# A change to a kernel

A Trainium2 kernel in raw Bass. Each change is traced through the code before it is run; then its result is given, and at the end why.

## The inputs

From the reference program:

~~~python
kernel_name = 'mk_lm_tower_d1_tok_ids768_r4_e3adf7'
~~~

The reference program's inputs, by name, type and shape:

~~~text
x: int32 [32, 128]
itok_BS_0_4999: int32 [32, 128]
mask_BS_i0_1: int32 [32, 128]
pos_BS: int32 [32, 128]
L0_tok_word_table: float32 [30522, 192]
L0_tok_domain_table: float32 [1250, 128]
L0_tok_pos_table: float32 [128, 192]
L0_tok_type_table: float32 [2, 192]
L0_tok_proj_w: float32 [192, 128]
L0_tok_proj_b: float32 [192]
L0_tok_ln_gamma: float32 [192]
L0_tok_ln_beta: float32 [192]
L0_attn_Wqr: float32 [192, 192]
L0_attn_Wqi: float32 [192, 192]
L0_attn_Wkr: float32 [192, 192]
L0_attn_Wki: float32 [192, 192]
L0_attn_Wv: float32 [192, 192]
L0_ffn_ln1_w: float32 [192]
L0_ffn_ln1_b: float32 [192]
L0_ffn_ln2_w: float32 [192]
L0_ffn_ln2_b: float32 [192]
L0_ffn_attn_qkv_w: float32 [192, 576]
L0_ffn_attn_qkv_b: float32 [576]
L0_ffn_attn_proj_w: float32 [192, 192]
L0_ffn_attn_proj_b: float32 [192]
L0_ffn_w_g: float32 [192, 8]
L0_ffn_exp_fc_w: float32 [8, 192, 768]
L0_ffn_exp_fc_b: float32 [8, 1, 768]
L0_ffn_exp_proj_w: float32 [8, 768, 192]
L0_ffn_exp_proj_b: float32 [8, 1, 192]
~~~

## The kernel

This version passes the check below. Parts that the changes do not touch are left out, as marked.

~~~python
from contextlib import ExitStack
import concourse.bass as bass
from concourse import mybir
F32 = mybir.dt.float32
F32R = mybir.dt.float32r
BF16 = mybir.dt.bfloat16
I32 = mybir.dt.int32
U32 = mybir.dt.uint32
ALU = mybir.AluOpType
ACT = mybir.ActivationFunctionType
AX = mybir.AxisListType
SEQS, SEQ, HID = 32, 128, 192
REST = HID - 128
TOKENS = SEQS * SEQ
HEADS, HEAD_DIM = 12, 16
GROUP = 4
GROUPS = SEQS // GROUP
BLOCKS = 3
JOBS = GROUP * BLOCKS
EXPERTS, TOPK, FF = 8, 2, 768
FF_CHUNKS = FF // 128
CAP = (TOPK * 5 * TOKENS) // (4 * EXPERTS)
CAP += CAP % 2
SLOTS = EXPERTS * CAP
CAP_TILES = CAP // 128
CHUNKS = [(0, 4), (4, 4), (8, 2)]
# ... lines 27 to 56 left out
class Phase:
# ... lines 58 to 65 left out
        self.pv_done = sem(f"{name}_pv_done")
# ... lines 67 to 70 left out
        self.step = {}
        self.sem, self.name = sem, name
    def named(self, what):
        if what not in self.step:
            self.step[what] = self.sem(f"{self.name}_{what}")
# ... lines 76 to 101 left out
def tower_kernel(nc, ids, kinds, word_table, domain_table, pos_table, kind_rows, domain_w, mag_qk, mag_v,
                 causal_qk, causal_qk_b, causal_v, ln_cols, rows, out_w, gate_w, fc_w, fc_b, pj_w, pj_b, out):
    ctx = ExitStack()
    with ctx:
        def sb(name, shape, dt=F32):
            return ctx.enter_context(nc.sbuf_tensor(name, shape, dt))
        def pb(name, shape):
# ... lines 109 to 116 stand in the diff
        resid = sb("resid", [128, SEQS, HID])
        xin = sb("xin", [128, SEQS, HID])
        logits = sb("logits", [128, SEQS, EXPERTS])
        ident = sb("ident", [128, 128])
        causal = sb("causal", [128, 128])
        zeros = sb("zeros", [128, HID])
# ... lines 123 to 125 left out
        w_hi = sb("w_hi", [128, 2, 3, 384], F32R)
        w_lo = sb("w_lo", [128, 2, 3, 384], F32R)
# ... lines 128 to 133 left out
        q_hi = sb("q_hi", [128, BLOCKS, GROUP, 128], F32R)
        q_lo = sb("q_lo", [128, BLOCKS, GROUP, 128], F32R)
        k_hi = sb("k_hi", [128, BLOCKS, GROUP, 2, 128], F32R)
        k_lo = sb("k_lo", [128, BLOCKS, GROUP, 2, 128], F32R)
# ... lines 138 to 140 left out
        vals = sb("vals", [128, GROUP, HEADS, 32])
# ... lines 142 to 151 left out
        work = sb("work", [128, 4096])
# ... lines 153 to 168 left out
        kind_hot = z_t[0:3, 1, :]
        gate_t = work[0:EXPERTS, 1536:2048]
        ctxn_t = work[:, 2048:2304].rearrange("p (c t) -> p c t", c=2)
        out_b = work[:, 2304:2304 + HID]
# ... lines 173 to 182 stand in the diff
        choice = sb("choice", [128, TOPK, SEQS])
        hot = scratch[:, 2, :].bitcast(BF16).rearrange("p (t e) -> p t e", e=EXPERTS)
        rank_e = work[:, 768:1280].rearrange("p (t e) -> p t e", e=EXPERTS)
# ... lines 186 to 193 stand in the diff
        mag = Phase(sem, "mag", front_fills_magnitude, back_turns, prep_fills_embedding, 2)
        cau = Phase(sem, "cau", front_fills_causal, back_fills_causal, prep_fills, 1)
        ring_full = [sem(f"ring_full{i}") for i in range(RING)]
        ring_free = [sem(f"ring_free{i}") for i in range(RING)]
        last = GROUPS - 1
# ... lines 199 to 216 left out
        zero_filled = sem("zero_filled")
# ... lines 218 to 224 left out
        z_kept = sem("z_kept")
        z_used = sem("z_used")
        raw = probs[:, :, :, :].rearrange("p j h k -> p (j h k)")
        def raw_weights(m):
# ... lines 229 to 235 stand in the diff
        hidden = raw.rearrange("p (u f t) -> p u f t", u=2, f=FF_CHUNKS)
# ... lines 237 to 252 stand in the diff
        fc_high = sem("fc_high")
        pj_loaded = [sem(f"pj_loaded{u}") for u in range(2)]
# ... lines 255 to 261 stand in the diff
        ex_high = sem("ex_high")
        FC_RING = 3
        fc_full = [sem(f"fc_full{i}") for i in range(FC_RING)]
        gelu_done = [sem(f"gelu_done{i}") for i in range(FC_RING)]
        y_full = [sem(f"y_full{i}") for i in range(2)]
        y_free = [sem(f"y_free{i}") for i in range(2)]
        y_stored = [sem(f"y_stored{i}") for i in range(OUT_RING)]
        rows_taken = [sem(f"rows_taken{i}") for i in range(TAKE_RING)]
# ... lines 270 to 275 stand in the diff
        @blk.sync
        def _(sp):
            n = 0
            def load(dst, src, done=const_loaded):
                sp.dma_start(dst, src).then_inc(done, 16)
# ... lines 281 to 292 left out
            for w_src, v_src, done, after in ((mag_qk, mag_v, mag_w_loaded, None),
# ... lines 294 to 296 left out
                if after is not None:
                    sp.wait_ge(mag.named("kinds_done"), GROUPS)
                load(raw_qk[:, 0, :, :], w_src[0:128, :, :], done)
                load(raw_qk[0:REST, 1, :, :], w_src[128:HID, :, :], done)
                load(raw_qk[REST:128, 1, :, :], w_src[128:HID, :, :], done)
                load(raw_v[:, 0, :], v_src[0:128, :], done)
                load(raw_v[0:REST, 1, :], v_src[128:HID, :], done)
# ... lines 304 to 318 stand in the diff
                    sp.wait_ge(raw_split, e + 1)
                    for dst, rows_ in ((raw_fc[:, 0, :], slice(0, 128)), (raw_fc[0:REST, 1, :], slice(128, HID)),
# ... lines 321 to 340 stand in the diff
            gp.memset(zeros[:, :], 0.0).then_inc(const_made, 1)
            gp.memset(half[:, :], -0.5)
            gp.memset(kind_hot[:, :], 1.0)
            gp.memset(ident[:, :], 0.0)
            gp.memset(causal[:, :], 0.0)
            gp.iota(kind_sc[:, 0:1], pattern=[[0, 1]], base=-1, channel_multiplier=2,
                    allow_small_or_imprecise_dtypes=True)
            gp.iota(kind_sc[:, 1:2], pattern=[[0, 1]], base=1, channel_multiplier=-1,
                    allow_small_or_imprecise_dtypes=True)
# ... lines 350 to 357 stand in the diff
                             pattern=[[-1, 128]], channel_multiplier=1)
            gp.affine_select(out=below[:, :], in_=below[:, :], compare_op=ALU.is_gt, fill=0.0, base=0,
                             pattern=[[1, 128]], channel_multiplier=-1)
            gp.affine_select(out=causal[:, :], in_=causal[:, :], compare_op=ALU.is_ge, fill=MASKED, base=0,
                             pattern=[[-1, 128]], channel_multiplier=1)
            gp.memset(vals[:, :, :, HEAD_DIM:HEAD_DIM + 1], 1.0).then_inc(ident_ready, 1)
            pool.wait_ge(const_loaded, CONST)
            def power(n, src, dst, eps, p, name, base):
                k = p.named(name + "_eps")
                gp.tensor_scalar(dst, src, eps, None, ALU.add).then_inc(k, 1)
                pool.wait_ge(k, n + 1)
                gp.tensor_tensor(dst, dst, half[:, 0:dst.shape[1]], ALU.pow).then_inc(p.named(name), 1)
            def gathers(g):
                pool.wait_ge(mag.named("emb_affine0"), g + 1)
                gp.tensor_copy(id_now[:, :, :], id_all[:, :, bass.ds(GROUP * g, GROUP)]).then_inc(id_copied, 1)
                pool.wait_ge(id_copied, g + 1)
                apart(pool)
                for table, dst, done, i in ((domain_table, got_dom, dom_got, 1), (word_table, got_word, word_got, 0),
                                            (pos_table, got_pos, pos_got, 2)):
                    for s in range(GROUP):
                        gp.indirect_dma_start(dst[:, s, :], None, table[:, :],
                                              bass.IndirectOffsetOnAxis(id_now[:, i, s:s + 1], 0)
                                              ).then_inc(done, 16)
            def embedding_norms(g):
# ... lines 382 to 385 left out
                apart(pool)
                power(g, moments[:, :, 1], rstd[:, 1, :], LN_EPS, mag, "x_rstd", 0)
            def negate_max_roots(g):
                for s in range(GROUP):
                    pool.wait_ge(mag.named("max_root_done"), GROUP * g + s + 1)
# ... lines 391 to 424 stand in the diff
                apart(pool)
                power(n, moments[:, :, 1], rstd[:, 0, :], LN_EPS, cau, "first_rstd", 0)
                k = cau.named("second_var")
                pool.wait_ge(cau.named("first_rstd"), n + 1)
                gp.tensor_tensor(rstd[:, 2, :], moments[:, :, 1], rstd[:, 0, :], ALU.mult).then_inc(k, 1)
                pool.wait_ge(k, 2 * n + 1)
                gp.tensor_tensor(rstd[:, 3, :], rstd[:, 2, :], rstd[:, 0, :], ALU.mult).then_inc(k, 1)
# ... lines 432 to 434 left out
            def negate_max(g):
                for s in range(GROUP):
                    pool.wait_ge(cau.scores_free, 2 * (JOBS * g + 3 * s + 3) + 2)
                    apart(pool)
                    gp.tensor_scalar(neg_max[:, s, :], row_max[:, s, :], -0.25, None,
                                     ALU.mult).then_inc(cau.neg_max_done, 1)
            def z_scale(g, s):
                n = GROUP * g + s
                pool.wait_ge(cau.named("z_moments"), n + 1)
                apart(pool)
                power(n, z_moments[:, 1:2], rstd[:, 4, 0:1], LN_EPS, cau, "z_rstd", 0)
            def keep_z(g, s):
                n = GROUP * g + s
                pool.wait_ge(z_ready, n + 1)
                gp.tensor_copy(xin[:, n, :], z[:, s % 2, :]).then_inc(z_kept, 1)
# ... lines 450 to 464 left out
            with pool.Fori(1, GROUPS - 1, 1) as g:
                one_pass(mag_loop, g)
            one_pass(mag_last, GROUPS - 1)
            one_pass(bridge, 0)
            with pool.Fori(1, GROUPS - 1, 1) as g:
# ... lines 470 to 478 stand in the diff
                pe.sem_inc(ring_free[i], 1)
            for p in (mag, cau):
                pe.sem_inc(p.scores_free, 2)
                pe.sem_inc(p.pv_done, 2)
                pe.sem_inc(p.ctx_copied, 1)
            def transpose(dst, src, n=128):
                return pe.transpose(dst, src, ident[0:n, 0:n])
            def split_product(dst, x, w_cols, v):
                pairs = ((x[0], w_cols[0]), (x[0], w_cols[1]), (x[1], w_cols[0]), (x[2], w_cols[2]),
# ... lines 488 to 496 left out
            def fill(p, g, f, place, d):
                i, n = place
                kind, s = f
# ... lines 500 to 507 left out
                elif kind == "proj":
# ... lines 509 to 511 left out
                    col = slice(128 * b, 128 * b + 128)
# ... lines 513 to 581 left out
            def values_product(p, gb, j, d):
# ... lines 583 to 591 left out
                last.then_inc(p.pv_done, 1)
# ... lines 593 to 603 left out
            pe.wait_ge(const_loaded, CONST)
# ... lines 605 to 612 left out
            with pe.Fori(1, GROUPS - 1, 1) as g:
                one_pass(cau_loop, g)
            one_pass(cau_last, GROUPS - 1)
            one_pass(tail, GROUPS)
            pe.wait_ge(hot_ready, 1)
# ... lines 618 to 623 stand in the diff
                pe.sem_inc(pj_used[i], 1)
            for i in range(FC_RING):
                pe.sem_inc(gelu_done[i], 1)
            for c in range(3):
# ... lines 628 to 634 stand in the diff
                    transpose(ps_x[i][:, 0:128], slot_x[c][:, t - t0, 0:128])
# ... lines 636 to 642 stand in the diff
                for t in (t0 + nt - 2, t0 + nt - 1):
                    pe.wait_ge(ex_turn_free[t % 2], e * (CAP_TILES // 2) + t // 2 + 2)
                tok = slice(0, 128 * nt)
                for f_ in range(FF_CHUNKS):
# ... lines 647 to 656 stand in the diff
                if c == 0:
                    pe.wait_ge(pj_loaded[u], 16 * r + 16)
                for i in range(FC_RING):
                    pe.wait_ge(gelu_done[i], e * 6 + 2 * c + 3)
                for t in range(t0, t0 + nt):
                    i, n = t % 2, e * (CAP_TILES // 2) + t // 2
                    pe.wait_ge(y_free[i], n + 1)
                    tok = slice(128 * (t - t0), 128 * (t - t0) + 128)
                    for f_ in range(FF_CHUNKS):
# ... lines 666 to 685 stand in the diff
            def split_weights_high(loaded, done, m):
                act.wait_ge(loaded, 6 * 16)
                raw_qk, raw_v = raw_weights(m)
                sc.activation(w_hi[:, :, 0:m, :], raw_qk, ACT.Copy).then_inc(done, 1)
                sc.activation(v_hi[:, :, :], raw_v, ACT.Copy).then_inc(done, 1)
            def fill(p, f, place, d):
                i, n = place
                kind, s = f
                src = ps_ring[:, i, :]
# ... lines 695 to 698 left out
                if kind == "xT":
                    two = slice(256 * s, 256 * s + 256)
                    by_chunk = src.rearrange("p (s c t) -> p c s t", s=2, c=2)
                    if p is mag:
                        sc.activation(x_hi[:, :, two].rearrange("p c (s t) -> p c s t", s=2), by_chunk,
                                      ACT.Copy).then_inc(p.high_done, 1)
# ... lines 705 to 713 left out
                elif kind == "proj":
# ... lines 715 to 719 left out
                    if p is mag:
                        sc.activation(dst, view, ACT.Copy).then_inc(p.high_done, 1)
# ... lines 722 to 766 left out
            def copy_ctx(p, gb, s):
                act.wait_ge(p.pv_done, JOBS * gb + 3 * s + 3 + 2)
                sc.activation(ctx_t[:, :, :], ps_ctx[:, 0:384].rearrange("p (b q) -> p b q", b=3),
                              ACT.Copy).then_inc(p.ctx_copied, 1)
# ... lines 771 to 795 left out
            act.wait_ge(const_loaded, CONST)
# ... lines 797 to 803 left out
            with act.Fori(1, GROUPS - 1, 1) as g:
                one_pass(cau_loop, g)
            one_pass(cau_last, GROUPS - 1)
# ... lines 807 to 817 stand in the diff
                    i, n = t % 2, e * (CAP_TILES // 2) + t // 2
                    act.wait_ge(ex_turn_full[i], n + 1)
                    if t > 0:
                        act.wait_ge(ex_turn_free[(t - 1) % 2], e * (CAP_TILES // 2) + (t - 1) // 2 + 2)
                    else:
                        act.wait_ge(ex_turn_free[1], e * (CAP_TILES // 2) + 1)
                    sc.activation(x_full[:, 0, 0:128], ps_x[i][:, 0:128], ACT.Identity, bias=ln_c[:, 6:7],
                                  scale=ln_c[:, 4:5])
                    sc.activation(x_full[:, 1, 0:128], ps_x[i][:, 128:256], ACT.Identity, bias=ln_c[:, 7:8],
                                  scale=ln_c[:, 5:6]).then_inc(ex_whole, 1)
            def gelus(e, c):
                nt = CHUNKS[c][1]
                for f_ in range(FF_CHUNKS):
                    i = f_ % FC_RING
                    act.wait_ge(fc_full[i], e * 6 + 2 * c + f_ // FC_RING + 1)
# ... lines 833 to 848 stand in the diff
            f = lambda a: a.bitcast(F32)
            def split_weights_low(loaded, high, done, m):
                dve.wait_ge(loaded, 6 * 16)
                dve.wait_ge(high, 2)
                raw_qk, raw_v = raw_weights(m)
                ve.tensor_tensor(w_lo[:, :, 0:m, :], raw_qk, f(w_hi[:, :, 0:m, :]),
                                 ALU.subtract).then_inc(done, 1)
                ve.tensor_tensor(v_lo[:, :, :], raw_v, f(v_hi[:, :, :]), ALU.subtract).then_inc(done, 1)
            def negate_imaginary_keys():
                for w in (w_hi, w_lo):
                    v = w[:, :, 2, :].rearrange("p c (h x) -> p c h x", x=32)[:, :, :, 0:HEAD_DIM]
                    ve.tensor_scalar(v, f(v), -1.0, None, ALU.mult).then_inc(mag_w_split, 1)
            def fill(p, g, fl, place):
                i, n = place
                kind, s = fl
                src = ps_ring[:, i, :]
# ... lines 865 to 867 left out
                if kind == "xT":
                    dve.wait_ge(p.high_done, high_count(p, g + 1 if kind == "xT" else g, fl))
                    if p is mag:
# ... lines 871 to 874 left out
                        ve.tensor_tensor(halves(x_hi[hl, 1, two]), by_chunk[hl, 1, :, :],
                                         halves(f(x_hi[hl, 1, two])), ALU.subtract).then_inc(free, 1)
                    else:
# ... lines 878 to 880 left out
                        ve.tensor_tensor(x_hi[hl, 1, two], x_full[hl, 1, :], f(x_hi[hl, 1, two]),
                                         ALU.subtract).then_inc(free, 1)
                elif kind == "proj":
                    dve.wait_ge(p.high_done, high_count(p, g + 1 if kind == "xT" else g, fl))
# ... lines 885 to 951 left out
            def high_count(p, g, fl):
                kind, s = fl
# ... lines 954 to 1005 left out
            def embedding_step(g, slot, places):
                tiles = resid[:, bass.ds(GROUP * g, GROUP), :]
# ... lines 1008 to 1022 left out
                elif slot in (16, 17):
                    i_row, op, src = ((0, ALU.mult, got_word[:, :, :]), (1, ALU.add, tiles))[slot - 16]
# ... lines 1025 to 1040 left out
            def causal_input_step(g, slot):
# ... lines 1042 to 1045 left out
                elif slot == 18:
# ... lines 1047 to 1054 left out
                    tiles = bass.ds(GROUP * g, GROUP)
                    ve.tensor_tensor(resid[:, tiles, :], resid[:, tiles, :], xin[:, tiles, :], ALU.add)
                elif slot == 20:
                    dve.wait_ge(cau.named("second_rstd"), g + 1)
                    for s in range(GROUP):
# ... lines 1060 to 1062 left out
                        ve.tensor_scalar(xn[:, s, 128:256].rearrange("p (c d) -> p c d", c=2),
                                         dup_view(xin[:, t, 128:HID]), r, None, ALU.mult).then_inc(cau.x_ready, 1)
# ... lines 1065 to 1081 left out
            def step(ins):
                count[0] += 1
                ins.then_inc(route, 1)
                dve.wait_ge(route, count[0])
            def route_tokens():
# ... lines 1087 to 1091 left out
                for t in range(SEQS):
                    last = ve.max_index(best_at[:, t, :], best[:, t, :], logits[:, t, :])
                step(last)
                ve.tensor_tensor(gap[:, 0, :], best[:, :, 1], best[:, :, 0], ALU.subtract).then_inc(gap_ready, 1)
# ... lines 1096 to 1102 stand in the diff
                dve.wait_ge(hot_ready, 1)
                total = ps_scores[:, 1, :].rearrange("p (t e) -> p t e", e=EXPERTS)
                for e in range(EXPERTS):
                    last = ve.tensor_tensor_scan(rank_e[:, :, e], one_f[:, :], total[:, :, e], 0.0,
# ... lines 1107 to 1112 left out
                ranks = rank[:, :, :].rearrange("p k t -> p (k t)")
                keeps = keep[:, :, :].rearrange("p k t -> p (k t)")
                step(ve.tensor_reduce(ranks, rank_e[:, :, :], AX.X, ALU.add))
                step(ve.tensor_scalar(keeps, ranks, float(CAP), None, ALU.is_lt))
                step(ve.tensor_scalar(slot_f[:, 0, :], keeps, -float(SLOTS), float(SLOTS), ALU.mult, ALU.add))
# ... lines 1118 to 1128 stand in the diff
                step(ve.tensor_tensor(weight[:, 1, :], gap[:, 1, :], weight[:, 0, :], ALU.mult))
# ... lines 1130 to 1141 stand in the diff
                    for t in range(t0, t0 + nt):
                        tok = slice(128 * (t - t0), 128 * (t - t0) + 128)
                        dve.wait_ge(ex_whole, e * CAP_TILES + t + 1)
                        ve.tensor_copy(x_hi[:, :, tok], x_full[:, :, 0:128]).then_inc(ex_high, 1)
                        dve.wait_ge(ex_high, e * CAP_TILES + t + 1)
                        ve.tensor_tensor(x_lo[:, tok], x_full[:, 0, 0:128], f(x_hi[:, 0, tok]), ALU.subtract)
                        ve.tensor_tensor(x_hi[hl, 1, tok], x_full[hl, 1, 0:128], f(x_hi[hl, 1, tok]),
                                         ALU.subtract).then_inc(ex_turn_free[t % 2], 1)
                def add_bias(e, c):
                    t0, nt = CHUNKS[c]
                    for t in range(t0, t0 + nt):
                        i, n = t % 2, e * (CAP_TILES // 2) + t // 2
                        dve.wait_ge(y_full[i], n + 1)
                        o = t % OUT_RING
                        if not (isinstance(e, int) and t < OUT_RING):
# ... lines 1157 to 1187 stand in the diff
            dve.sem_inc(z_kept, 2)
            dve.wait_ge(ident_ready, 1)
            dve.wait_ge(const_loaded, CONST)
            split_weights_low(mag_w_loaded, mag_w_high, mag_w_split, 3)
# ... lines 1192 to 1199 left out
            dve.wait_ge(mag.ctx_done, SEQS)
# ... lines 1201 to 1208 left out
def kernel(**inputs):
# ... lines 1210 to 1226 left out
    chunks = lambda a: np.stack([a[0:128], np.concatenate([a[128:], a[128:]])], axis=1)
# ... lines 1228 to 1258 left out
~~~

## The check

Each version is built for the chip and then run in the instruction-level simulator with its race detector on. The run must end, and the outputs must be finite and agree with the reference within bounds. A version can fail by a data race, a semaphore race, a deadlock, NaN or inf, wrong values, a read of memory that it has not written, or a refusal by the build. The simulator fills memory that was never written with NaN and refuses most reads of bytes that still belong to an earlier tile. The race detector takes semaphore waits and drains, with what follows from them, as order. Queue order serves between TensorE's matmuls and transposes, except in the row-tile case below; on another engine it does not order a compute instruction's write after an earlier compute instruction's read, whatever the distance. It also counts as data races, when nothing orders them, two engines on one PSUM bank and 32-partition quadrant, reads included; two matmuls from different row tiles of one tiling mode into one bank and quadrant; and two Pool instructions in which different Q7 cores both read or both write the same 16 partitions, the cores being counted from each operand's start partition. A wait on an engine's compute instruction covers its earlier compute instructions. Most reads of SBUF or PSUM bytes last written under another tensor's name are refused, padding included.

## Change 1, to the kernel above

~~~diff
--- before.py
+++ after.py
@@ -109,8 +109,8 @@
             return ctx.enter_context(nc.psum_tensor(name, shape, F32))
         def sem(name):
             return ctx.enter_context(nc.semaphore(name))
-        slot_in = nc.dram_tensor("slot_in", [SLOTS, HID], F32, kind="Internal").ap()
-        slot_out = nc.dram_tensor("slot_out", [SLOTS, HID], F32, kind="Internal").ap()
+        token_in = nc.dram_tensor("token_in", [TOKENS, 256], F32, kind="Internal").ap()
+        token_out = nc.dram_tensor("token_out", [TOPK * TOKENS, HID], F32, kind="Internal").ap()
         ps_scores = pb("ps_scores", [128, 4, 512])
         ps_ctx = pb("ps_ctx", [128, 512])
         ps_ring = pb("ps_ring", [128, RING, 512])
@@ -173,10 +173,11 @@
         x_full = sb("x_full", [128, 2, 256])
         z_stats = sb("z_stats", [128, 6])
         z_moments = sb("z_moments", [128, 2])
-        number_e = sb("number_e", [128, EXPERTS])
+        number = work[:, 3840:3968]
         below = sb("below", [128, 128], BF16)
         ones_b = sb("ones_b", [128, 128], BF16)
         one_f = sb("one_f", [128, TOPK * SEQS])
+        token_no = work[:, 1472:1536]
         scratch = work[:, 0:1536].rearrange("p (a n) -> p a n", n=256)
         best = scratch[:, 0, :].rearrange("p (t e) -> p t e", e=8)
         best_at = scratch[:, 1, :].bitcast(U32).rearrange("p (t e) -> p t e", e=8)
@@ -186,8 +187,18 @@
         rank = sb("rank", [128, TOPK, SEQS])
         keep = sb("keep", [128, TOPK, SEQS])
         slot_f = work[:, 1280:1472].rearrange("p (a n) -> p a n", a=3)
-        put_at = sb("put_at", [128, TOPK * SEQS], I32)
-        take_at = sb("take_at", [128, TOPK * SEQS], I32)
+        at_i = scratch[:, 0, :].bitcast(I32).rearrange("p (a n) -> p a n", a=4)
+        at_f = scratch[:, 1, :].rearrange("p (a n) -> p a n", a=4)
+        LOW, HIGH = 128, SLOTS // 128
+        PAIRS_AT_ONCE, HOT_RING = 4, 3
+        low_hot = q_hi[:, :, :, :].rearrange("p b s k -> p (b s k)").rearrange(
+            "p (r c n) -> p r c n", r=HOT_RING, c=PAIRS_AT_ONCE)
+        high_hot = q_lo[:, :, :, :].rearrange("p b s k -> p (b s k)")[:, 0:HOT_RING * PAIRS_AT_ONCE * HIGH].rearrange(
+            "p (r c n) -> p r c n", r=HOT_RING, c=PAIRS_AT_ONCE)
+        slots_now = sb("slots_now", [128, 2, 2, CAP_TILES], I32)
+        of_slot = scratch[:, 2, 0:240].rearrange("p (a n) -> p a n", a=3)
+        slot_src = sb("slot_src", [128, HIGH], I32)
+        slot_dst = sb("slot_dst", [128, HIGH], I32)
         weight = sb("weight", [128, TOPK, SEQS])
         gap = sb("gap", [128, 3, SEQS])
         fc_bias = sb("fc_bias", [128, EXPERTS, FF_CHUNKS])
@@ -229,7 +240,9 @@
             place, n = (raw, 3 * 768) if m == 3 else (work, 2 * 768)
             return (place[:, 0:n].rearrange("p (c m n) -> p c m n", c=2, m=m),
                     place[:, n:n + 2 * HID].rearrange("p (c n) -> p c n", c=2))
-        raw_fc = work[:, 0:2 * FF].rearrange("p (c n) -> p c n", c=2)
+        raw_fc = vals[:, :, :, :].rearrange("p s h d -> p (s h d)").rearrange("p (c n) -> p c n", c=2)
+        fc_hi = k_hi[:, :, :, :, :].rearrange("p b s m k -> p (b s m k)").rearrange("p (u c n) -> p u c n", u=2, c=2)
+        fc_lo = k_lo[:, :, :, :, :].rearrange("p b s m k -> p (b s m k)").rearrange("p (u c n) -> p u c n", u=2, c=2)
         pj_w_sb = work[:, 2 * FF:2 * FF + 2 * FF_CHUNKS * HID].rearrange("p (u c n) -> p u c n", u=2, c=FF_CHUNKS)
         pj_bias = got[:, 0:EXPERTS * HID].rearrange("p (e n) -> p e n", e=EXPERTS)
         slot_x = [square[:, i, :, :, :].rearrange("p h m k -> p h (m k)") for i in range(2)] + [xn[:, 0:2, :]]
@@ -237,16 +250,21 @@
         OUT_RING = 5
         slot_y = z_t[:, :, :].rearrange("p c t -> p (c t)")[:, 0:OUT_RING * HID].rearrange(
             "p (t d) -> p t d", t=OUT_RING)
-        TAKE_RING = 16
-        taken = raw.rearrange("p (r k d) -> p r k d", r=TAKE_RING, k=TOPK)
+        TAKE_TILES, TAKE_RING = 4, 4
+        taken = raw.rearrange("p (r k t d) -> p r k t d", r=TAKE_RING, k=TOPK, t=TAKE_TILES)
         ps_x = [ps_ring[:, 2, :], ps_ctx[:, :]]
         route = sem("route")
         hot_ready = sem("hot_ready")
         ranked = sem("ranked")
         gap_ready = sem("gap_ready")
         gap_exp = sem("gap_exp")
-        put_ready = sem("put_ready")
-        slots_put = sem("slots_put")
+        hots_made = sem("hots_made")
+        hots_used = sem("hots_used")
+        mapped = sem("mapped")
+        map_ready = sem("map_ready")
+        rows_stored = sem("rows_stored")
+        number_made = sem("number_made")
+        slots_copied = sem("slots_copied")
         bias_loaded = sem("bias_loaded")
         raw_loaded = sem("raw_loaded")
         raw_split = sem("raw_split")
@@ -255,7 +273,6 @@
         pj_used = [sem(f"pj_used{u}") for u in range(2)]
         x_loaded = [sem(f"x_loaded{c}") for c in range(3)]
         x_turned = [sem(f"x_turned{c}") for c in range(3)]
-        fc_used = sem("fc_used")
         ex_turn_full = [sem(f"ex_turn_full{i}") for i in range(2)]
         ex_turn_free = [sem(f"ex_turn_free{i}") for i in range(2)]
         ex_whole = sem("ex_whole")
@@ -270,6 +287,8 @@
         first_added = sem("first_added")
         token_done = sem("token_done")
         out_stored = sem("out_stored")
+        CONST = 14 * 16
+        ZERO_FILLS = TOPK * TOKENS // 1024
         blk = ctx.enter_context(nc.Block())
         def apart(eng):
             eng.sem_inc(wait_ended, 1)
@@ -304,15 +323,21 @@
                 load(raw_v[REST:128, 1, :], v_src[128:HID, :], done)
                 if after is None:
                     sp.wait_ge(const_made, 1)
-                    for t in range(SLOTS // 1280):
-                        sp.dma_start(slot_in[1280 * t:1280 * (t + 1), :].rearrange("(k p) d -> p k d", p=128),
-                                     zeros[:, :].unsqueeze(1).to_broadcast([128, 10, HID])
+                    for t in range(ZERO_FILLS):
+                        sp.dma_start(token_out[1024 * t:1024 * (t + 1), :].rearrange("(k p) d -> p k d", p=128),
+                                     zeros[:, :].unsqueeze(1).to_broadcast([128, 8, HID])
                                      ).then_inc(zero_filled, 16)
             sp.dma_start(fc_bias[:, :, :], fc_b).then_inc(bias_loaded, 16)
             sp.wait_ge(mag.named("emb_affine0"), GROUPS + 1)
             for e in range(EXPERTS):
                 sp.dma_start(pj_bias[:, e, :], pj_b[e:e + 1, :].to_broadcast([128, HID])).then_inc(bias_loaded, 16)
-            sp.wait_ge(slots_put, 16 * TOPK * SEQS)
+            with sp.Fori(0, GROUPS, 1) as g:
+                sp.wait_ge(z_kept, GROUP * g + GROUP + 2)
+                rows_ = token_in[bass.ds(GROUP * 128 * g, GROUP * 128), :].rearrange("(t p) d -> p t d", p=128)
+                tiles = xin[:, bass.ds(GROUP * g, GROUP), :]
+                sp.dma_start(rows_[:, :, 0:HID], tiles).then_inc(rows_stored, 16)
+                sp.dma_start(rows_[:, :, HID:256], tiles[:, :, 128:HID]).then_inc(rows_stored, 16)
+            sp.wait_ge(cau.pv_done, JOBS * GROUPS + 2)
             with sp.Fori(0, EXPERTS // 2, 1) as r:
                 for u in range(2):
                     e = r * 2 + u
@@ -321,20 +346,20 @@
                                        (raw_fc[REST:128, 1, :], slice(128, HID))):
                         sp.dma_start(dst, fc_w[bass.ds(e, 1), rows_, :].rearrange("e p n -> p (e n)")
                                      ).then_inc(raw_loaded, 16)
+                    sp.wait_ge(hot_ready, 1)
                     sp.wait_ge(pj_used[u], r + 1)
                     sp.dma_start(pj_w_sb[:, u, :, :], pj_w[bass.ds(e, 1), :, :].rearrange(
                         "e (c p) n -> p (e c) n", p=128)).then_inc(pj_loaded[u], 16)
-                    for c, (t0, nt) in enumerate(CHUNKS):
-                        sp.wait_ge(x_turned[c], e + 1)
-                        src = slot_in[bass.ds(e * CAP + t0 * 128, nt * 128), :].rearrange("(t p) d -> p t d", p=128)
-                        sp.dma_start(slot_x[c][:, :, 0:HID], src).then_inc(x_loaded[c], 16)
-                        sp.dma_start(slot_x[c][:, :, HID:256], src[:, :, 128:HID]).then_inc(x_loaded[c], 16)
-            for t in range(0, SEQS, 4):
-                sp.wait_ge(token_done, t + 4)
-                sp.dma_start(out[t:t + 4].rearrange("t p d -> p t d"), resid[:, t:t + 4, :]).then_inc(out_stored, 16)
-            sp.wait_ge(out_stored, 16 * (SEQS // 4))
-            sp.wait_ge(zero_filled, 16 * (SLOTS // 1280))
-        CONST = 14 * 16
+            for i in range(OUT_RING):
+                sp.wait_ge(y_stored[i], 16 * EXPERTS * CAP_TILES // OUT_RING)
+            for q in range(SEQS // TAKE_TILES):
+                o = q % TAKE_RING
+                if q >= TAKE_RING:
+                    sp.wait_ge(token_done, TAKE_TILES * (q - TAKE_RING + 1))
+                for k in range(TOPK):
+                    row = k * TOKENS + 128 * TAKE_TILES * q
+                    sp.dma_start(taken[:, o, k, :, :], token_out[row:row + 128 * TAKE_TILES, :].rearrange(
+                        "(t p) d -> p t d", p=128)).then_inc(rows_taken[o], 16)
         @blk.gpsimd
         def _(pool):
             gp = nc.gpsimd
@@ -350,8 +375,6 @@
             gp.memset(below[:, :], 1.0)
             gp.memset(ones_b[:, :], 1.0)
             gp.memset(one_f[:, :], 1.0)
-            gp.iota(number_e[:, :], pattern=[[1, EXPERTS]], base=0, channel_multiplier=0,
-                    allow_small_or_imprecise_dtypes=True)
             gp.memset(vals[:, :, :, :], 0.0).then_inc(const_made, 1)
             pool.wait_ge(const_made, 2)
             gp.affine_select(out=ident[:, :], in_=ident[:, :], compare_op=ALU.not_equal, fill=1.0, base=0,
@@ -391,34 +414,46 @@
                     apart(pool)
                     gp.tensor_scalar(neg_max[:, s, :], row_root[:, s, :], -1.0, None,
                                      ALU.mult).then_inc(mag.neg_max_done, 1)
-            def put_tokens():
-                pool.wait_ge(put_ready, 1)
-                pool.wait_ge(zero_filled, 16 * (SLOTS // 1280))
-                pool.wait_ge(z_kept, SEQS + 2)
-                for k in range(TOPK):
-                    for t in range(SEQS):
-                        c = k * SEQS + t
-                        gp.indirect_dma_start(slot_in[:, :], bass.IndirectOffsetOnAxis(put_at[:, c:c + 1], 0),
-                                              xin[:, t, :], None, bounds_check=SLOTS - 1, oob_is_err=False
-                                              ).then_inc(slots_put, 16)
-            def store_slots():
-                with pool.Fori(0, EXPERTS, 1) as e:
+            def take_row(u, t):
+                c, (t0, nt) = next((c, at) for c, at in enumerate(CHUNKS) if at[0] <= t < sum(at))
+                gp.indirect_dma_start(slot_x[c][:, t - t0, :], None, token_in[:, :],
+                                      bass.IndirectOffsetOnAxis(slots_now[:, u, 0, t:t + 1], 0)
+                                      ).then_inc(x_loaded[c], 16)
+            def put_row(e, u, t):
+                pool.wait_ge(y_free[t % 2], e * (CAP_TILES // 2) + t // 2 + 2)
+                apart(pool)
+                gp.indirect_dma_start(token_out[:, :], bass.IndirectOffsetOnAxis(slots_now[:, u, 1, t:t + 1], 0),
+                                      slot_y[:, t % OUT_RING, :], None, bounds_check=TOPK * TOKENS - 1,
+                                      oob_is_err=False).then_inc(y_stored[t % OUT_RING], 16)
+            def slots_at_hand(e, u):
+                tiles = bass.ds(e * CAP_TILES, CAP_TILES)
+                gp.tensor_copy(slots_now[:, u, 0, :], slot_src[:, tiles]).then_inc(slots_copied, 1)
+                gp.tensor_copy(slots_now[:, u, 1, :], slot_dst[:, tiles]).then_inc(slots_copied, 1)
+                pool.wait_ge(slots_copied, e * 2 + 2)
+                apart(pool)
+            def move_rows():
+                pool.wait_ge(map_ready, 2)
+                slots_at_hand(0, 0)
+                pool.wait_ge(rows_stored, 2 * 16 * GROUPS)
+                for t in range(CAP_TILES):
+                    take_row(0, t)
+                pool.wait_ge(zero_filled, 16 * ZERO_FILLS)
+                def expert(e, u, more):
+                    if more:
+                        slots_at_hand(e + 1, 1 - u)
                     for t in range(CAP_TILES):
-                        i = t % 2
-                        pool.wait_ge(y_free[i], e * (CAP_TILES // 2) + t // 2 + 2)
-                        gp.dma_start(slot_out[bass.ds(e * CAP + 128 * t, 128), :], slot_y[:, t % OUT_RING, :]
-                                     ).then_inc(y_stored[t % OUT_RING], 16)
-            def take_rows():
-                for i in range(OUT_RING):
-                    pool.wait_ge(y_stored[i], 16 * EXPERTS * CAP_TILES // OUT_RING)
-                for t in range(SEQS):
-                    if t >= TAKE_RING:
-                        pool.wait_ge(token_done, t - TAKE_RING + 1)
-                    for k in range(TOPK):
-                        c = k * SEQS + t
-                        gp.indirect_dma_start(taken[:, t % TAKE_RING, k, :], None, slot_out[:, :],
-                                              bass.IndirectOffsetOnAxis(take_at[:, c:c + 1], 0)
-                                              ).then_inc(rows_taken[t % TAKE_RING], 16)
+                        for c, (t0, nt) in enumerate(CHUNKS):
+                            if more and t == t0:
+                                pool.wait_ge(x_turned[c], e + 2)
+                                apart(pool)
+                        if more:
+                            take_row(1 - u, t)
+                        put_row(e, u, t)
+                with pool.Fori(0, EXPERTS // 2 - 1, 1) as r:
+                    expert(r * 2, 0, True)
+                    expert(r * 2 + 1, 1, True)
+                expert(EXPERTS - 2, 0, True)
+                expert(EXPERTS - 1, 1, False)
             def layer_norm_scales(g):
                 n = g
                 pool.wait_ge(cau.named("moments"), n + 1)
@@ -470,9 +505,11 @@
                 one_pass(cau_loop, g)
             one_pass(cau_last, GROUPS - 1)
             one_pass(tail, GROUPS)
-            put_tokens()
-            store_slots()
-            take_rows()
+            gp.iota(number, pattern=[[1, 128]], base=0, channel_multiplier=0,
+                    allow_small_or_imprecise_dtypes=True)
+            gp.iota(token_no, pattern=[[0, TOPK], [128, SEQS]], base=1, channel_multiplier=1,
+                    allow_small_or_imprecise_dtypes=True).then_inc(number_made, 1)
+            move_rows()
         @blk.tensor
         def _(pe):
             for i in range(RING):
@@ -618,6 +655,15 @@
             hots = hot[:, :, :].rearrange("p t e -> p (t e)")
             pe.matmul(ps_scores[:, 0, :], below[:, :], hots, start=True, stop=True)
             pe.matmul(ps_scores[:, 1, :], ones_b[:, :], hots, start=True, stop=True).then_inc(ranked, 1)
+            chunks = TOPK * SEQS // PAIRS_AT_ONCE
+            for q in range(chunks):
+                pe.wait_ge(hots_made, q + 1)
+                k, at = divmod(q, chunks // TOPK)
+                for j in range(PAIRS_AT_ONCE):
+                    last = pe.matmul(ps_scores[:, 2 + k, 0:HIGH], low_hot[:, q % HOT_RING, j, :],
+                                     high_hot[:, q % HOT_RING, j, :], start=(at == 0 and j == 0),
+                                     stop=(at == chunks // TOPK - 1 and j == PAIRS_AT_ONCE - 1))
+                last.then_inc(hots_used, 1)
             for i in range(2):
                 pe.sem_inc(ex_turn_free[i], 1)
                 pe.sem_inc(y_free[i], 1)
@@ -628,7 +674,7 @@
                 pe.sem_inc(x_turned[c], 1)
             def turn_x(e, c):
                 t0, nt = CHUNKS[c]
-                pe.wait_ge(x_loaded[c], 32 * e + 32)
+                pe.wait_ge(x_loaded[c], e * (16 * nt) + 16 * nt)
                 for t in range(t0, t0 + nt):
                     i, n = t % 2, e * (CAP_TILES // 2) + t // 2
                     pe.wait_ge(ex_turn_free[i], n + 1)
@@ -636,7 +682,7 @@
                     transpose(ps_x[i][:, 128:256], slot_x[c][:, t - t0, 128:256]).then_inc(ex_turn_full[i], 1)
                 pe.transpose(ps_scores[0:32, 3, 0:128], slot_x[c][:, nt - 1, 0:32], ident[:, :]
                              ).then_inc(x_turned[c], 1)
-            def first_layer(e, c):
+            def first_layer(u, e, c):
                 t0, nt = CHUNKS[c]
                 if c == 0:
                     pe.wait_ge(raw_split, e + 2)
@@ -647,10 +693,9 @@
                     i = f_ % FC_RING
                     pe.wait_ge(gelu_done[i], e * 6 + 2 * c + f_ // FC_RING + 1)
                     col = slice(128 * f_, 128 * f_ + 128)
-                    wh = w_hi[:, :, :, :].rearrange("p c m n -> p c (m n)")
-                    wl = w_lo[:, :, :, :].rearrange("p c m n -> p c (m n)")
                     split_product(ps_scores[:, i, tok], (x_hi[:, 0, tok], x_lo[:, tok], x_hi[:, 1, tok]),
-                                  (wh[:, 0, col], wl[:, 0, col], wh[:, 1, col], wl[:, 1, col]), False
+                                  (fc_hi[:, u, 0, col], fc_lo[:, u, 0, col], fc_hi[:, u, 1, col],
+                                   fc_lo[:, u, 1, col]), False
                                   ).then_inc(fc_full[i], 1)
             def second_layer(r, u, e, c):
                 t0, nt = CHUNKS[c]
@@ -666,20 +711,25 @@
                         last = pe.matmul(ps_ring[:, i, 0:HID], hidden[:, c % 2, f_, tok], pj_w_sb[:, u, f_, :],
                                          start=(f_ == 0), stop=(f_ == FF_CHUNKS - 1))
                     last.then_inc(y_full[i], 1)
-            with pe.Fori(0, EXPERTS // 2, 1) as r:
-                for u in range(2):
-                    e = r * 2 + u
-                    turn_x(e, 0)
-                    first_layer(e, 0)
-                    turn_x(e, 1)
-                    second_layer(r, u, e, 0)
-                    first_layer(e, 1)
-                    turn_x(e, 2)
-                    second_layer(r, u, e, 1)
-                    first_layer(e, 2)
-                    pe.transpose(ps_scores[0:32, 3, 0:128], ident[:, 0:32], ident[:, :]).then_inc(fc_used, 1)
-                    second_layer(r, u, e, 2)
-                    pe.transpose(ps_scores[0:32, 3, 0:128], ident[:, 0:32], ident[:, :]).then_inc(pj_used[u], 1)
+            def expert(r, u, more):
+                e = r * 2 + u
+                first_layer(u, e, 0)
+                turn_x(e, 1)
+                second_layer(r, u, e, 0)
+                first_layer(u, e, 1)
+                turn_x(e, 2)
+                second_layer(r, u, e, 1)
+                first_layer(u, e, 2)
+                if more:
+                    turn_x(e + 1, 0)
+                second_layer(r, u, e, 2)
+                pe.transpose(ps_scores[0:32, 3, 0:128], ident[:, 0:32], ident[:, :]).then_inc(pj_used[u], 1)
+            turn_x(0, 0)
+            with pe.Fori(0, EXPERTS // 2 - 1, 1) as r:
+                expert(r, 0, True)
+                expert(r, 1, True)
+            expert(EXPERTS // 2 - 1, 0, True)
+            expert(EXPERTS // 2 - 1, 1, False)
         @blk.scalar
         def _(act):
             sc = nc.scalar
@@ -807,11 +857,10 @@
             one_pass(tail, GROUPS)
             act.wait_ge(gap_ready, 1)
             sc.activation(gap[:, 1, :], gap[:, 0, :], ACT.Exp).then_inc(gap_exp, 1)
-            def expert_weights_high(e):
+            def expert_weights_high(e, u):
                 act.wait_ge(raw_loaded, 48 * e + 48)
-                act.wait_ge(fc_used, e + 1)
-                sc.activation(w_hi[:, :, 0:2, :], raw_fc.rearrange("p c (m n) -> p c m n", m=2),
-                              ACT.Copy).then_inc(fc_high, 1)
+                apart(act)
+                sc.activation(fc_hi[:, u, :, :], raw_fc, ACT.Copy).then_inc(fc_high, 1)
             def whole_x(e, c):
                 t0, nt = CHUNKS[c]
                 for t in range(t0, t0 + nt):
@@ -833,16 +882,28 @@
                     apart(act)
                     sc.activation(hidden[:, c % 2, f_, 0:128 * nt], ps_scores[:, i, 0:128 * nt], ACT.Gelu,
                                   bias=fc_bias[:, e, f_:f_ + 1]).then_inc(gelu_done[i], 1)
-            act.sem_inc(fc_used, 1)
-            act.wait_ge(bias_loaded, 16 * (1 + EXPERTS))
-            with act.Fori(0, EXPERTS, 1) as e:
-                expert_weights_high(e)
-                whole_x(e, 0)
+            def expert(e, u, more):
                 gelus(e, 0)
                 whole_x(e, 1)
+                if more:
+                    expert_weights_high(e + 1, 1 - u)
                 gelus(e, 1)
                 whole_x(e, 2)
                 gelus(e, 2)
+                if more:
+                    whole_x(e + 1, 0)
+            act.wait_ge(bias_loaded, 16 * (1 + EXPERTS))
+            expert_weights_high(0, 0)
+            whole_x(0, 0)
+            with act.Fori(0, EXPERTS // 2 - 1, 1) as r:
+                expert(r * 2, 0, True)
+                expert(r * 2 + 1, 1, True)
+            expert(EXPERTS - 2, 0, True)
+            expert(EXPERTS - 1, 1, False)
+            for t in range(0, SEQS, 4):
+                act.wait_ge(token_done, t + 4)
+                act.dma_start(out[t:t + 4].rearrange("t p d -> p t d"), resid[:, t:t + 4, :]).then_inc(out_stored, 16)
+            act.wait_ge(out_stored, 16 * (SEQS // 4))
         @blk.vector
         def _(dve):
             ve = nc.vector
@@ -1096,7 +1157,8 @@
                 step(ve.tensor_copy(choice[:, :, :], best_at[:, :, 0:TOPK].rearrange("p t k -> p k t")))
                 chosen = choice[:, :, :].rearrange("p k t -> p (k t)")
                 pairs = TOPK * SEQS
-                ve.tensor_tensor(hot[:, :, :], number_e[:, :].unsqueeze(1).to_broadcast([128, pairs, EXPERTS]),
+                dve.wait_ge(number_made, 1)
+                ve.tensor_tensor(hot[:, :, :], number[:, 0:EXPERTS].unsqueeze(1).to_broadcast([128, pairs, EXPERTS]),
                                  chosen.unsqueeze(2).to_broadcast([128, pairs, EXPERTS]),
                                  ALU.is_equal).then_inc(hot_ready, 1)
                 dve.wait_ge(ranked, 1)
@@ -1118,11 +1180,34 @@
                 step(ve.tensor_tensor(slot_f[:, 0, :], slot_f[:, 0, :], ranks, ALU.add))
                 step(ve.scalar_tensor_tensor(out=slot_f[:, 0, :], in0=chosen, scalar=float(CAP),
                                              in1=slot_f[:, 0, :], op0=ALU.mult, op1=ALU.add))
-                ve.tensor_copy(put_at[:, :], slot_f[:, 0, :]).then_inc(put_ready, 1)
-                step(ve.tensor_scalar(slot_f[:, 1, :], ranks, float(CAP - 1), None, ALU.min))
-                step(ve.scalar_tensor_tensor(out=slot_f[:, 2, :], in0=chosen, scalar=float(CAP),
-                                             in1=slot_f[:, 1, :], op0=ALU.mult, op1=ALU.add))
-                ve.tensor_copy(take_at[:, :], slot_f[:, 2, :]).then_inc(put_ready, 1)
+                low_i, high_i, low, high = at_i[:, 0, :], at_i[:, 1, :], at_f[:, 0, :], at_f[:, 1, :]
+                step(ve.tensor_copy(at_i[:, 2, :], slot_f[:, 0, :]))
+                step(ve.tensor_scalar(low_i, at_i[:, 2, :], LOW - 1, None, ALU.bitwise_and))
+                step(ve.tensor_scalar(high_i, at_i[:, 2, :], LOW.bit_length() - 1, None, ALU.logical_shift_right))
+                step(ve.tensor_copy(low, low_i))
+                step(ve.tensor_copy(high, high_i))
+                for q in range(pairs // PAIRS_AT_ONCE):
+                    if q >= HOT_RING:
+                        dve.wait_ge(hots_used, q - HOT_RING + 1)
+                    some = slice(PAIRS_AT_ONCE * q, PAIRS_AT_ONCE * (q + 1))
+                    ve.tensor_tensor(low_hot[:, q % HOT_RING, :, :],
+                                     number.unsqueeze(1).to_broadcast([128, PAIRS_AT_ONCE, LOW]),
+                                     low[:, some].unsqueeze(2).to_broadcast([128, PAIRS_AT_ONCE, LOW]), ALU.is_equal)
+                    for j in range(PAIRS_AT_ONCE):
+                        c = PAIRS_AT_ONCE * q + j
+                        last = ve.tensor_scalar(high_hot[:, q % HOT_RING, j, :], number[:, 0:HIGH], high[:, c:c + 1],
+                                                token_no[:, c:c + 1], ALU.is_equal, ALU.mult)
+                    last.then_inc(hots_made, 1)
+                dve.wait_ge(hots_used, pairs // PAIRS_AT_ONCE)
+                second, token, empty = (of_slot[:, i, :] for i in range(3))
+                step(ve.tensor_copy(second, ps_scores[:, 3, 0:HIGH]))
+                step(ve.tensor_tensor(token, second, ps_scores[:, 2, 0:HIGH], ALU.add))
+                ve.tensor_scalar(slot_src[:, :], token, -1.0, 0.0, ALU.add, ALU.max).then_inc(map_ready, 1)
+                step(ve.tensor_scalar(second, second, 0.0, float(TOKENS), ALU.is_gt, ALU.mult))
+                step(ve.tensor_scalar(empty, token, 0.0, float(4 * TOKENS), ALU.is_equal, ALU.mult))
+                step(ve.tensor_tensor(token, token, second, ALU.add))
+                step(ve.tensor_tensor(token, token, empty, ALU.add))
+                ve.tensor_scalar(slot_dst[:, :], token, -1.0, None, ALU.add).then_inc(map_ready, 1)
                 dve.wait_ge(gap_exp, 1)
                 step(ve.tensor_scalar(gap[:, 2, :], gap[:, 1, :], 1.0, None, ALU.add))
                 step(ve.reciprocal(weight[:, 0, :], gap[:, 2, :]))
@@ -1130,12 +1215,11 @@
                 step(ve.tensor_tensor(weight[:, :, :], weight[:, :, :], keep[:, :, :], ALU.mult))
             def experts():
                 dve.wait_ge(bias_loaded, 16 * (1 + EXPERTS))
-                dve.sem_inc(raw_split, 1)
-                def split_weights(e):
+                def split_weights(e, u):
                     dve.wait_ge(raw_loaded, 48 * e + 48)
                     dve.wait_ge(fc_high, e + 1)
-                    ve.tensor_tensor(w_lo[:, :, 0:2, :], raw_fc.rearrange("p c (m n) -> p c m n", m=2),
-                                     f(w_hi[:, :, 0:2, :]), ALU.subtract).then_inc(raw_split, 1)
+                    ve.tensor_tensor(fc_lo[:, u, :, :], raw_fc, f(fc_hi[:, u, :, :]), ALU.subtract
+                                     ).then_inc(raw_split, 1)
                 def split_x(e, c):
                     t0, nt = CHUNKS[c]
                     hl = slice(REST, 128)
@@ -1157,31 +1241,41 @@
                             dve.wait_ge(y_stored[o], e * (16 * CAP_TILES // OUT_RING) + 16 * (t // OUT_RING))
                         ve.tensor_tensor(slot_y[:, o, :], ps_ring[:, i, 0:HID], pj_bias[:, e, :], ALU.add
                                          ).then_inc(y_free[i], 1)
-                def expert(e):
-                    split_weights(e)
-                    split_x(e, 0)
+                def expert(e, u, more):
                     split_x(e, 1)
+                    if more:
+                        split_weights(e + 1, 1 - u)
                     add_bias(e, 0)
                     split_x(e, 2)
                     add_bias(e, 1)
+                    if more:
+                        split_x(e + 1, 0)
                     add_bias(e, 2)
-                expert(0)
-                with dve.Fori(1, EXPERTS, 1) as e:
-                    expert(e)
+                split_weights(0, 0)
+                split_x(0, 0)
+                expert(0, 0, True)
+                expert(1, 1, True)
+                with dve.Fori(1, EXPERTS // 2 - 1, 1) as r:
+                    expert(r * 2, 0, True)
+                    expert(r * 2 + 1, 1, True)
+                expert(EXPERTS - 2, 0, True)
+                expert(EXPERTS - 1, 1, False)
             def combine():
                 for t in range(SEQS + 1):
                     if t < SEQS:
-                        o = t % TAKE_RING
-                        dve.wait_ge(rows_taken[o], 16 * TOPK * (t // TAKE_RING + 1))
-                        ve.scalar_tensor_tensor(out=resid[:, t, :], in0=taken[:, o, 0, :],
+                        q, at = divmod(t, TAKE_TILES)
+                        dve.wait_ge(rows_taken[q % TAKE_RING], 16 * TOPK * (q // TAKE_RING + 1))
+                        ve.scalar_tensor_tensor(out=resid[:, t, :], in0=taken[:, q % TAKE_RING, 0, at, :],
                                                 scalar=weight[:, 0, t:t + 1], in1=resid[:, t, :],
                                                 op0=ALU.mult, op1=ALU.add).then_inc(first_added, 1)
                     if t > 0:
                         b = t - 1
+                        q, at = divmod(b, TAKE_TILES)
                         dve.wait_ge(first_added, b + 1)
-                        ve.scalar_tensor_tensor(out=resid[:, b, :], in0=taken[:, b % TAKE_RING, 1, :],
+                        ve.scalar_tensor_tensor(out=resid[:, b, :], in0=taken[:, q % TAKE_RING, 1, at, :],
                                                 scalar=weight[:, 1, b:b + 1], in1=resid[:, b, :],
                                                 op0=ALU.mult, op1=ALU.add).then_inc(token_done, 1)
+            dve.sem_inc(raw_split, 1)
             dve.sem_inc(mag.max_done, 2)
             dve.sem_inc(mag.named("emb_affine0"), 1)
             dve.sem_inc(z_used, 2)
~~~

### Trace

**Step 1. Hunks, in order.**
- DRAM: `slot_in`/`slot_out` become `token_in` [4096, 256] and `token_out` [8192, 192].
- SBUF views: `number` = work 3840:3968, `token_no` = work 1472:1536, `at_i`/`at_f`/`of_slot` in `scratch`, `low_hot` in `q_hi`, `high_hot` in `q_lo`; new `slots_now`, `slot_src`, `slot_dst`.
- `raw_fc` moves to `vals`; `fc_hi`/`fc_lo` are two-deep in `k_hi`/`k_lo`; `taken` holds four tiles per slot.
- Semaphores: `put_ready`, `slots_put`, `fc_used` go; `hots_made`, `hots_used`, `mapped`, `map_ready`, `rows_stored`, `number_made`, `slots_copied` come.
- SP: zero fill of `token_out`, stores of `xin` to `token_in`, weight loads, plain loads of `taken`.
- Pool: gathers and scatters per slot tile, with `slots_now` double-buffered; the iotas of `number` and `token_no` stand after the passes, before `move_rows()`.
- PE: map matmuls in banks 2 and 3 of `ps_scores`; `turn_x(e+1, 0)` runs early.
- ACT: weights split one expert ahead; output stores.
- DVE: slot map, experts 0, 1, 6, 7 peeled around a `Fori`, new `combine`.

**Step 2. Shapes and space.** CAP = 2·5·4096/32 = 1280, SLOTS = 10240, HIGH = 80, CAP_TILES = 10. `low_hot` needs 3·4·128 = 1536 elements, exactly `q_hi`. `high_hot` takes 960 of 1536. `fc_hi` is 2·2·768 = 3072, which is `k_hi`. `raw_fc` is 1536, which is `vals`. `taken` is 4·2·4·192 = 6144, the old 16·2·192. `pj_w_sb` covers work 1536:3840, so `number` starts where it ends. `slot_f` ends at 1472, where `token_no` starts. No view collides here.

**Step 3. Does the slot map come out right?** Slot s gives low = s & 127 and high = s >> 7. The matmul yields out[low, high] = the 1-based token number. Dropped pairs have s ≥ 10240, so high ≥ 80 matches no entry of `number[:, 0:HIGH]`. An empty slot gets 4·4096 − 1 = 16383, beyond `bounds_check=TOPK * TOKENS - 1` = 8191, and is skipped. Token numbers reach 4096 through F32R. The Trainium skill does not say how many bits F32R keeps; odd numbers up to 4095 need 12 significant bits. This stays a small doubt.

**Step 4. Hot ring.** At q = 3 DVE waits `hots_used` ≥ 1, when chunk 0 is read; at q = 15 it waits ≥ 13, when chunk 12 (15 % 3 = 0 = 12 % 3) is read. PE waits `hots_made` ≥ q + 1, signalled by the last of four `tensor_scalar`, which covers the earlier ones. Each PSUM group has its own bank, 2 or 3, so one start does not clear the other's bits. Could PE write those banks while DVE reads them? `turn_x(0, 0)` waits `x_loaded[0]` ≥ 64, Pool's gathers wait `map_ready` ≥ 2, and that follows DVE's reads. Ordered.

**Step 5. Weight buffers.** `expert_weights_high(e + 1, 1 - u)` writes what `first_layer(e - 1, 2)` read. ACT has by then passed `gelus(e, 0)`, whose `fc_full` comes from later PE matmuls, so the reads are over. DVE's `fc_lo` write waits `fc_high` behind that. `raw_fc` is reloaded at `raw_split` ≥ e + 1, after DVE's subtract, which itself waited for ACT. The first load waits `cau.pv_done` ≥ 12·8 + 2 = 98. Sound.

**Step 6. Can the pipeline lock?** PE runs `first_layer(e,2)`, `turn_x(e+1,0)`, `second_layer(e,2)`. ACT runs `gelus(e,2)`, `whole_x(e+1,0)`. DVE runs `add_bias(e,1)`, `split_x(e+1,0)`, `add_bias(e,2)`. The orders match. Pool's take for e + 1 waits `x_turned[c]` ≥ e + 2, which PE gives in expert e. Chunk 2 at t = 8 needs `turn_x(e, 2)`, ahead of which stand only y tiles 0–3 in `second_layer(e,0)`; `y_free` for those needs DVE and not a later store. No cycle appears.

**Step 7. Is `slot_y` still guarded?** OUT_RING = 5, so tile t uses slot t % 5. In `add_bias` the guard is `if not (isinstance(e, int) and t < OUT_RING):` before `dve.wait_ge(y_stored[o], e * (16 * CAP_TILES // OUT_RING) + 16 * (t // OUT_RING))`. It drops the wait for a Python integer e at t = 0..4. Before the change only `expert(0)` had an integer, where the slots are indeed fresh. Now the calls are `expert(0, 0, True)`, `expert(1, 1, True)`, then the `Fori`, then `expert(EXPERTS - 2, 0, True)` and `expert(EXPERTS - 1, 1, False)`.

By hand: e = 0, t = 0..4 has no wait and needs none. e = 0, t = 5 waits `y_stored[0]` ≥ 16, the store of tile 0. Pool then issues `put_row(0, 0, 5)`, a DMA that reads `slot_y[:, 0, :]` and raises `y_stored[0]` to 32. At e = 1, t = 0, o = 0, `isinstance(1, int)` is true and 0 < 5, so the wait for 32 is skipped. DVE writes `slot_y[:, 0, :]` after only `y_full[0]`. The same holds for t = 1..4, and again for e = 6 and e = 7.

**Step 8. Does another chain order it?** `y_full[0]` comes from PE, which waits `y_free` (DVE), `gelu_done` (ACT) and `pj_loaded` (SP). SP's load of `pj_w_sb` waits `pj_used[u]`, a PE signal. Pool's gathers for expert 1 wait `x_turned` and signal `x_loaded` on their own DMAs. `y_stored` is waited on only by DVE in `add_bias` and by SP after all weight loads. For t = 2..4 the gathers that PE has awaited by then are each issued before the scatter that reads the same slot (tiles 7..9): the Trainium skill's DMA page says that two DMAs through one engine are not ordered and that the completion semaphore is the order available. So for t = 2..4 nothing orders DVE's write against the DMA's read of the same bytes.

**Step 9. A second place of the same kind: `slots_now`.** `slots_at_hand(e + 1, 1 - u)` writes `slots_now[:, 1 - u, 1, :]`, which `put_row(e - 1, 1 - u, 9)`, issued just before, reads as offsets. Pool has waited on no `y_stored`, and `apart` is only a `sem_inc`. Scatters of tiles 5–9 of expert e − 1 are unordered with the copy. The gather half is covered by `x_turned`. This too looks like a race.

**Step 10. Remaining places.** `taken` slots are reloaded after `token_done` ≥ 4(q − 3), so both readers are done; `rows_taken` counts 32 per pass. `rows_stored` reaches 2·16·8 = 256, as awaited. `zero_filled` reaches 16·8 = 128 before the first scatter.

**Step 11. Weighing.** The certain fault is the missing `y_stored` wait for integer e = 1, met in expert 1; it needs no particular timing to be unordered. The `slots_now` overwrite is a second candidate around the same point. If timing happened to be kind, values would still be right, so a race report is the expected first failure. The forecast is a data race.

Verdict before the run: it fails with a data race (chance of passing: 4 in 100).

### Result

The version failed with a data race.

~~~text
RaceCondition: Single-core race (core 0)
WRITE(slots_now) without proper synchronization with prior op READ(slots_now) that updates y_stored0 to 32, but this WRITE only waited on y_stored0 >= 16.
Prior Instruction I-807 :  PL DMACopy out=[dt.float32@token_out_set:[[192, 8192], [1, 192]]] in=[dt.float32@z_t_set:[[1024, 128], [1, 192]], dt.int32@slots_now_set+15:[[40, 128], [1, 1]], R[Pool_val_8191_805]] queue=qPoolDynamic mode=Copy oob_is_err=False cce_op=AluOpType.bypass single_packet=False ant_dge_precooked=False  update:S[y_stored0]+=16
Current Instruction I-853 :  PL TensorCopy out=[dt.int32@slots_now_set+10:[[40, 128], [1, 10]]] in=[dt.int32@slot_dst_set:R[Pool_tmp_854][[80, 128], [1, 10]]]  update:S[slots_copied]++1
~~~

## Trying a fix

Step 9 names this overwrite: expert 1's copy writes `slots_now_set+10`, whose element 15 tile 5's scatter of expert 0 reads until `y_stored0` is 32; the copy waited for 16. Pool must await `32 * e`. Step 7's skipped wait for integers 1, 6 and 7 is mended too.

~~~diff
--- before.py
+++ after.py
@@ -441,4 +441,7 @@
                 def expert(e, u, more):
                     if more:
+                        for i in range(OUT_RING):
+                            pool.wait_ge(y_stored[i], e * (16 * CAP_TILES // OUT_RING))
+                        apart(pool)
                         slots_at_hand(e + 1, 1 - u)
                     for t in range(CAP_TILES):
@@ -1238,5 +1241,5 @@
                         dve.wait_ge(y_full[i], n + 1)
                         o = t % OUT_RING
-                        if not (isinstance(e, int) and t < OUT_RING):
+                        if not (isinstance(e, int) and e == 0 and t < OUT_RING):
                             dve.wait_ge(y_stored[o], e * (16 * CAP_TILES // OUT_RING) + 16 * (t // OUT_RING))
                         ve.tensor_tensor(slot_y[:, o, :], ps_ring[:, i, 0:HID], pj_bias[:, e, :], ALU.add
~~~

Each `y_stored` gains 32 per expert, so the new waits count every scatter of expert e - 1 and none of expert e, which Pool issues later. They await only scatters already issued, so no cycle arises. Integer experts 1, 6 and 7 now await their `slot_y` readers. The risks are a wait for count 0 in a register loop, and a later fault in `combine` or in the F32R token numbers that this race hid; both look modest. Chance of passing: 82 in 100.

The patched version passed the check.

The pass confirms that the two edits together suffice; the patched version was not run on a chip. The first removes the reported race by ordering the copy behind the full counts of the scatters that read the old offsets. It gives up an overlap: the source-offset copy, which needed no such wait, and the gathers for expert e + 1 now also stand behind expert e - 1's last scatters. No run tested the `e == 0` edit alone, so it is not proven separately; by the code it is needed.

## Why change 1 failed

Deciding rule (from the message and the Trainium skill's DMA page): only the full completion count shows that a DMA is finished. Before the change the routing offset tables were never refilled: `put_at` and `take_at` were written once, and the stores to `slot_out` used no table. `id_now` was refilled for each group, behind a wait on `mag.named("emb_affine0")`; the change leaves that alone. On DVE, `expert(0)` was the sole call with a Python integer.

On a chip the table race is unclear: the Trainium skill has Q7 cores generating the descriptors and warns that consecutive Pool instructions are no barrier between cores; when the offsets are read stays open here.

The trace in hindsight. Step 9 found the reported pair; step 11 ranked it "a second candidate" behind `slot_y`, and the message names `slots_now`. Step 7's skipped wait is true by the code, but it was not reported and not run as a separate failure; the patched version lacks it through `e == 0`.

False: step 6, "ahead of which stand only y tiles 0–3"; `first_layer(u, e, 0)`, `turn_x(e, 1)` and `first_layer(u, e, 1)` also precede `turn_x(e, 2)`. Its "which PE gives in expert e" is false for chunk 0 too: `turn_x(e, 0)` runs in expert e-1, or before the loop for e=0. Its conclusion of no cycle agrees with the pass.

The patched version settles in the simulator step 3's doubt over F32R token numbers; the chip stays open.

To carry over. When a double-buffered offset table feeds indirect DMAs, check that the refill is ordered after every DMA that reads the old offsets, as by waits for their full completion counts. When loop trips are peeled with Python integers, recheck each `isinstance` guard that meant the first trip alone.
